# Re-basing the start values of the `added` and `term_made` semaphores in the attention stage, with every displayed wait on them

A Trainium2 kernel in raw Bass, reviewed for correctness before it was run.

## The reference

~~~python
import numpy as np
import jax
import jax.numpy as jnp
def _softmax(x, axis=-1):
    return jax.nn.softmax(x, axis=axis)
def _gelu(x):
    return jax.nn.gelu(x, approximate=True)
def _silu(x):
    return jax.nn.silu(x)
def _sigmoid(x):
    return jax.nn.sigmoid(x)
def _layernorm(x, axis=-1, eps=1e-5):
    m = jnp.mean(x, axis=axis, keepdims=True)
    v = jnp.var(x, axis=axis, keepdims=True)
    return (x - m) / jnp.sqrt(v + eps)
def _scatter_add(tgt, idx, src, axis=0):
    return tgt.at[idx].add(src)
def _segment_sum(src, seg, n):
    return jax.ops.segment_sum(src, seg, n)
kernel_name = 'mk_conv_preact_d2_conv_nchw192_3fbcc0'
def setup_inputs(seed: int = 0):
    np.random.seed(seed)
    _w = jnp.asarray
    def _rec_inputs():
        import jax
        import jax.numpy as jnp
        _gk = jax.random.key(seed)
        x = -0.0001476 + 0.9999 * jax.random.normal(jax.random.fold_in(_gk, 1), (64, 192, 56, 56), jnp.float32)
        return x
    x = _rec_inputs()
    def _L0_conv_setup():
        import math
        import jax, jax.numpy as jnp
        import numpy as np
        def _positionalencoding2d(d_model, height, width):
            pe = np.zeros((d_model, height, width), dtype=np.float32)
            dm = d_model // 2
            div_term = np.exp(np.arange(0.0, dm, 2.0) * -(math.log(10000.0) / dm))
            pos_w = np.arange(0.0, width)[:, None]
            pos_h = np.arange(0.0, height)[:, None]
            sw = np.sin(pos_w * div_term).T[:, None, :]
            cw = np.cos(pos_w * div_term).T[:, None, :]
            sh = np.sin(pos_h * div_term).T[:, :, None]
            ch = np.cos(pos_h * div_term).T[:, :, None]
            pe[0:dm:2] = np.repeat(sw, height, axis=1)
            pe[1:dm:2] = np.repeat(cw, height, axis=1)
            pe[dm::2] = np.repeat(sh, width, axis=2)
            pe[dm + 1::2] = np.repeat(ch, width, axis=2)
            return pe
        def _distance_tensor(k):
            i = np.arange(k, dtype=np.float32) + 0.5 - k / 2.0
            d = np.sqrt(i[:, None] ** 2 + i[None, :] ** 2)
            return d.astype(np.float32)
        B, DIM, H, W = (64, 192, 56, 56)
        K, FEMB, FORD = (55, 32, 64)
        key = jax.random.key(seed)
        ks = jax.random.split(key, 5)
        x = jax.random.normal(ks[0], (B, DIM, H, W), dtype=jnp.float32)
        z = jnp.asarray(_positionalencoding2d(FEMB, K, K))[None]
        distance_map = jnp.asarray(_distance_tensor(K))[None, None]
        fast, slow, target = (0.3, 1.5, 0.01)
        max_d, min_d = (math.log(target) / fast, math.log(target) / slow)
        deltas = (jnp.linspace(min_d, max_d, DIM, dtype=jnp.float32) / K)[None, :, None, None]
        s1 = 1.0 / math.sqrt(FEMB)
        s2 = 1.0 / math.sqrt(FORD)
        W1 = jax.random.normal(ks[1], (FORD, FEMB), dtype=jnp.float32) * s1
        W2 = jax.random.normal(ks[2], (FORD, FORD), dtype=jnp.float32) * s2
        W3 = jax.random.normal(ks[3], (DIM, FORD), dtype=jnp.float32) * s2
        b1 = jnp.zeros((FORD,), jnp.float32)
        b2 = jnp.zeros((FORD,), jnp.float32)
        f1 = jnp.ones((1, FORD, 1, 1), jnp.float32)
        f2 = jnp.ones((1, FORD, 1, 1), jnp.float32)
        shift = jnp.zeros((1, DIM, 1, 1), jnp.float32)
        bias = jax.random.normal(ks[4], (1, DIM, 1, 1), dtype=jnp.float32)
        return {'x': x, 'z': z, 'W1': W1, 'b1': b1, 'f1': f1, 'W2': W2, 'b2': b2, 'f2': f2, 'W3': W3, 'deltas': deltas, 'shift': shift, 'bias': bias, 'distance_map': distance_map}
    _L0_conv_all = _L0_conv_setup()
    _L0_conv_in = {k: v for k, v in _L0_conv_all.items() if k in ('z', 'W1', 'b1', 'f1', 'W2', 'b2', 'f2', 'W3', 'deltas', 'shift', 'bias', 'distance_map', )}
    del _L0_conv_all
    def _L1_conv_setup():
        import jax, jax.numpy as jnp
        import numpy as np
        B, C, N, M = (4, 192, 160, 160)
        HEADS, DH = (4, 32)
        HID = HEADS * DH
        NMEM = 4
        SCALE = DH ** (-0.5)
        def _rms(x, g):
            n = jnp.sqrt(jnp.sum(x * x, axis=1, keepdims=True))
            gshape = (1, -1) + (1,) * (x.ndim - 2)
            return x / jnp.maximum(n, 1e-12) * g.reshape(gshape) * jnp.sqrt(jnp.asarray(x.shape[1], x.dtype))
        def _axial_attn(q_ft, k_ft, v_map, rep, Wq, Wk, Wv, mem_kv, Wo, bo, gq, gk, gv):
            b = q_ft.shape[0]
            q = jnp.einsum('hdc,bcq->bhqd', Wq.reshape(HEADS, DH, -1), _rms(q_ft, gq))
            k = jnp.einsum('hdc,bck->bhkd', Wk.reshape(HEADS, DH, -1), _rms(k_ft, gk))
            v = jnp.einsum('hdc,bckr->bhkrd', Wv.reshape(HEADS, DH, -1), _rms(v_map, gv))
            v_sum = v.sum(axis=3)
            mem_k, mem_v = (mem_kv[0], mem_kv[1])
            s_k = jnp.einsum('bhqd,bhkd->bhqk', q, k) * SCALE
            s_m = jnp.einsum('bhqd,hjd->bhqj', q, mem_k) * SCALE
            mx = jnp.maximum(s_k.max(-1), s_m.max(-1))
            e_k = jnp.exp(s_k - mx[..., None])
            e_m = jnp.exp(s_m - mx[..., None])
            Z = e_m.sum(-1) + rep * e_k.sum(-1)
            out = (jnp.einsum('bhqj,hjd->bhqd', e_m, mem_v) + jnp.einsum('bhqk,bhkd->bhqd', e_k, v_sum)) / Z[..., None]
            out = out.transpose(0, 2, 1, 3).reshape(b, -1, HID)
            return jnp.einsum('ck,bqk->bcq', Wo, out) + bo[None, :, None]
        key = jax.random.key(seed)
        ks = jax.random.split(key, 8)
        std = 0.05
        return {'x': jax.random.normal(ks[0], (B, C, N, M), jnp.float32), 'gq': jnp.ones((C,), jnp.float32), 'gk': jnp.ones((C,), jnp.float32), 'gv': jnp.ones((C,), jnp.float32), 'Wq': jax.random.normal(ks[1], (HID, C), jnp.float32) * std, 'Wk': jax.random.normal(ks[2], (HID, C), jnp.float32) * std, 'Wv': jax.random.normal(ks[3], (HID, C), jnp.float32) * std, 'mem_kv': jax.random.normal(ks[4], (2, HEADS, NMEM, DH), jnp.float32), 'Wo': jax.random.normal(ks[5], (C, HID), jnp.float32) * std, 'bo': jnp.zeros((C,), jnp.float32), 'Wr': jax.random.normal(ks[6], (C, 2 * C), jnp.float32) * std}
    _L1_conv_all = _L1_conv_setup()
    _L1_conv_in = {k: v for k, v in _L1_conv_all.items() if k in ('gq', 'gk', 'gv', 'Wq', 'Wk', 'Wv', 'mem_kv', 'Wo', 'bo', 'Wr', )}
    del _L1_conv_all
    return {
        "x": x,
        "L0_conv_z": _L0_conv_in["z"],
        "L0_conv_W1": _L0_conv_in["W1"],
        "L0_conv_b1": _L0_conv_in["b1"],
        "L0_conv_f1": _L0_conv_in["f1"],
        "L0_conv_W2": _L0_conv_in["W2"],
        "L0_conv_b2": _L0_conv_in["b2"],
        "L0_conv_f2": _L0_conv_in["f2"],
        "L0_conv_W3": _L0_conv_in["W3"],
        "L0_conv_deltas": _L0_conv_in["deltas"],
        "L0_conv_shift": _L0_conv_in["shift"],
        "L0_conv_bias": _L0_conv_in["bias"],
        "L0_conv_distance_map": _L0_conv_in["distance_map"],
        "L1_conv_gq": _L1_conv_in["gq"],
        "L1_conv_gk": _L1_conv_in["gk"],
        "L1_conv_gv": _L1_conv_in["gv"],
        "L1_conv_Wq": _L1_conv_in["Wq"],
        "L1_conv_Wk": _L1_conv_in["Wk"],
        "L1_conv_Wv": _L1_conv_in["Wv"],
        "L1_conv_mem_kv": _L1_conv_in["mem_kv"],
        "L1_conv_Wo": _L1_conv_in["Wo"],
        "L1_conv_bo": _L1_conv_in["bo"],
        "L1_conv_Wr": _L1_conv_in["Wr"],
    }
def reference(x, L0_conv_z, L0_conv_W1, L0_conv_b1, L0_conv_f1, L0_conv_W2, L0_conv_b2, L0_conv_f2, L0_conv_W3, L0_conv_deltas, L0_conv_shift, L0_conv_bias, L0_conv_distance_map, L1_conv_gq, L1_conv_gk, L1_conv_gv, L1_conv_Wq, L1_conv_Wk, L1_conv_Wv, L1_conv_mem_kv, L1_conv_Wo, L1_conv_bo, L1_conv_Wr):
    import jax
    import jax.numpy as jnp
    def _L0_conv_ref(x, z, W1, b1, f1, W2, b2, f2, W3, deltas, shift, bias, distance_map):
        import math
        import jax, jax.numpy as jnp
        import numpy as np
        def _positionalencoding2d(d_model, height, width):
            pe = np.zeros((d_model, height, width), dtype=np.float32)
            dm = d_model // 2
            div_term = np.exp(np.arange(0.0, dm, 2.0) * -(math.log(10000.0) / dm))
            pos_w = np.arange(0.0, width)[:, None]
            pos_h = np.arange(0.0, height)[:, None]
            sw = np.sin(pos_w * div_term).T[:, None, :]
            cw = np.cos(pos_w * div_term).T[:, None, :]
            sh = np.sin(pos_h * div_term).T[:, :, None]
            ch = np.cos(pos_h * div_term).T[:, :, None]
            pe[0:dm:2] = np.repeat(sw, height, axis=1)
            pe[1:dm:2] = np.repeat(cw, height, axis=1)
            pe[dm::2] = np.repeat(sh, width, axis=2)
            pe[dm + 1::2] = np.repeat(ch, width, axis=2)
            return pe
        def _distance_tensor(k):
            i = np.arange(k, dtype=np.float32) + 0.5 - k / 2.0
            d = np.sqrt(i[:, None] ** 2 + i[None, :] ** 2)
            return d.astype(np.float32)
        h = jnp.einsum('bchw,oc->bohw', z, W1) + b1[None, :, None, None]
        h = jnp.sin(f1 * h)
        h = jnp.einsum('bchw,oc->bohw', h, W2) + b2[None, :, None, None]
        h = jnp.sin(f2 * h)
        k = jnp.einsum('bchw,oc->bohw', h, W3)
        decay = jnp.exp(-distance_map * jnp.abs(deltas))
        k = k * (decay + shift)
        B, C, H, W = x.shape
        Kh, Kw = (k.shape[-2], k.shape[-1])
        s = (H + Kh - 1, W + Kw - 1)
        xf = jnp.fft.rfft2(x, s)
        kf = jnp.fft.rfft2(k[0], s)
        y = jnp.fft.irfft2(xf * kf[None], s)
        y = y[..., Kh // 2:Kh // 2 + H, Kw // 2:Kw // 2 + W]
        return y + bias * x
    def _L1_conv_ref(x, gq, gk, gv, Wq, Wk, Wv, mem_kv, Wo, bo, Wr):
        import jax, jax.numpy as jnp
        import numpy as np
        B, C, N, M = (4, 192, 160, 160)
        HEADS, DH = (4, 32)
        HID = HEADS * DH
        NMEM = 4
        SCALE = DH ** (-0.5)
        def _rms(x, g):
            n = jnp.sqrt(jnp.sum(x * x, axis=1, keepdims=True))
            gshape = (1, -1) + (1,) * (x.ndim - 2)
            return x / jnp.maximum(n, 1e-12) * g.reshape(gshape) * jnp.sqrt(jnp.asarray(x.shape[1], x.dtype))
        def _axial_attn(q_ft, k_ft, v_map, rep, Wq, Wk, Wv, mem_kv, Wo, bo, gq, gk, gv):
            b = q_ft.shape[0]
            q = jnp.einsum('hdc,bcq->bhqd', Wq.reshape(HEADS, DH, -1), _rms(q_ft, gq))
            k = jnp.einsum('hdc,bck->bhkd', Wk.reshape(HEADS, DH, -1), _rms(k_ft, gk))
            v = jnp.einsum('hdc,bckr->bhkrd', Wv.reshape(HEADS, DH, -1), _rms(v_map, gv))
            v_sum = v.sum(axis=3)
            mem_k, mem_v = (mem_kv[0], mem_kv[1])
            s_k = jnp.einsum('bhqd,bhkd->bhqk', q, k) * SCALE
            s_m = jnp.einsum('bhqd,hjd->bhqj', q, mem_k) * SCALE
            mx = jnp.maximum(s_k.max(-1), s_m.max(-1))
            e_k = jnp.exp(s_k - mx[..., None])
            e_m = jnp.exp(s_m - mx[..., None])
            Z = e_m.sum(-1) + rep * e_k.sum(-1)
            out = (jnp.einsum('bhqj,hjd->bhqd', e_m, mem_v) + jnp.einsum('bhqk,bhkd->bhqd', e_k, v_sum)) / Z[..., None]
            out = out.transpose(0, 2, 1, 3).reshape(b, -1, HID)
            return jnp.einsum('ck,bqk->bcq', Wo, out) + bo[None, :, None]
        row_ft = x.mean(axis=3)
        col_ft = x.mean(axis=2)
        row_attn = _axial_attn(row_ft, col_ft, x.transpose(0, 1, 3, 2), N, Wq, Wk, Wv, mem_kv, Wo, bo, gq, gk, gv)
        col_attn = _axial_attn(col_ft, row_ft, x, M, Wq, Wk, Wv, mem_kv, Wo, bo, gq, gk, gv)
        Wr1, Wr2 = (Wr[:, :C], Wr[:, C:])
        out = jnp.einsum('dc,bcn->bdn', Wr1, row_attn)[:, :, :, None] + jnp.einsum('dc,bcm->bdm', Wr2, col_attn)[:, :, None, :]
        return out
    def _gn(v, G=32, eps=1e-5):
        B_, C_, H_, W_ = v.shape
        g = v.reshape(B_, G, C_ // G, H_, W_)
        m = jnp.mean(g, axis=(2, 3, 4), keepdims=True)
        s = jnp.var(g, axis=(2, 3, 4), keepdims=True)
        return ((g - m) / jnp.sqrt(s + eps)).reshape(v.shape)
    def _ln_c(v, eps=1e-6):
        m = jnp.mean(v, axis=1, keepdims=True)
        s = jnp.var(v, axis=1, keepdims=True)
        return (v - m) / jnp.sqrt(s + eps)
    def _ln_t(v, eps=1e-5):
        m = jnp.mean(v, axis=-1, keepdims=True)
        s = jnp.var(v, axis=-1, keepdims=True)
        return (v - m) / jnp.sqrt(s + eps)
    def _to_tokens(v):
        B_, C_, H_, W_ = v.shape
        return v.reshape(B_, C_, H_ * W_).transpose(0, 2, 1)
    def _from_tokens(t, like):
        B_, C_, H_, W_ = like.shape
        return t.transpose(0, 2, 1).reshape(B_, C_, H_, W_)
    x = x + _L0_conv_ref(_gn(x), L0_conv_z, L0_conv_W1, L0_conv_b1, L0_conv_f1, L0_conv_W2, L0_conv_b2, L0_conv_f2, L0_conv_W3, L0_conv_deltas, L0_conv_shift, L0_conv_bias, L0_conv_distance_map)
    x = x + _L1_conv_ref(_gn(x), L1_conv_gq, L1_conv_gk, L1_conv_gv, L1_conv_Wq, L1_conv_Wk, L1_conv_Wv, L1_conv_mem_kv, L1_conv_Wo, L1_conv_bo, L1_conv_Wr)
    return x
_drawn_inputs = setup_inputs
def setup_inputs(seed=0):
    import zlib
    import numpy as np
    out = dict(_drawn_inputs(seed))
    spreads = {'L0_conv_b1': (0.0, 0.1),
     'L0_conv_f1': (1.0, 0.2),
     'L0_conv_b2': (0.0, 0.1),
     'L0_conv_f2': (1.0, 0.2),
     'L0_conv_shift': (0.0, 0.1),
     'L1_conv_gq': (1.0, 0.6),
     'L1_conv_gk': (1.0, 0.6),
     'L1_conv_gv': (1.0, 0.6),
     'L1_conv_bo': (0.0, 1.29)}
    factors = {'L1_conv_Wq': 8.0,
     'L1_conv_Wk': 8.0,
     'L1_conv_Wv': 6.388,
     'L1_conv_mem_kv': 8.0,
     'L1_conv_Wo': 6.308}
    for name, (base, spread) in spreads.items():
        noise = np.random.default_rng([zlib.crc32(name.encode()), seed]).standard_normal(out[name].shape)
        drawn = base * np.exp(spread * noise) if base else spread * noise
        out[name] = jnp.asarray(drawn.astype(out[name].dtype))
    for name, factor in factors.items():
        out[name] = (out[name] * factor).astype(out[name].dtype)
    return out
~~~

## The kernel before

This version passed the check below.

Parts that the change does not touch are left out, as marked.

~~~python
from contextlib import ExitStack
import numpy as np
import concourse.bass as bass
from concourse import mybir
ALU = mybir.AluOpType
ACT = mybir.ActivationFunctionType
F32 = mybir.dt.float32
AX = mybir.AxisListType
B, C, H, W = 64, 192, 56, 56
KH = 55
MID = KH // 2
GROUPS, CG = 32, C // 32
FEMB, FORD = 32, 64
L = H + MID
U = L // 2 + 1
NE = 2 * W - 1
HB = B // 2
HALF = 64
KP = HALF + H
EPS = 1e-5
WP = 64
HC = C // 2
A_UNITS = [3, 3, 3, 3, 2, 2]
B_UNITS, B_MM = 6, 7
T_UNITS, T_MM = 8, 4
D_UNITS, D_BQ = 4, 8
# ... lines 27 to 50 left out
def filters(nc, d, khat):
    NPOS = KH * KH
    NCH = 7
    CH = NPOS // 7 + 1
    chunks = [(a, min(a + CH, NPOS)) for a in range(0, NPOS, CH)]
    PI = float(np.pi)
    INV2PI = float(np.float32(1 / (2 * np.pi)))
    ROUND = float(1.5 * 2 ** 23)
    TWO_PI_HI = 6.28125
    TWO_PI_LO = float(np.float32(2 * np.pi - 6.28125))
    PI_IN = 3.1415925
    JB = 5
    with ExitStack() as ctx:
        sb = lambda n, s: ctx.enter_context(nc.sbuf_tensor("f_" + n, s, F32))
        sem = lambda n: ctx.enter_context(nc.semaphore("f_" + n))
# ... lines 66 to 81 left out
        pnet = ctx.enter_context(nc.psum_tensor("f_pnet", [128, 2, 512], F32))
        pk = ctx.enter_context(nc.psum_tensor("f_pk", [128, 2, 512], F32))
        pf = ctx.enter_context(nc.psum_tensor("f_pf", [128, 2, 512], F32))
# ... lines 85 to 89 left out
        NB = KH // JB
        with nc.Block() as block:
# ... lines 92 to 115 left out
            LOADS = 14 * 16
# ... lines 117 to 173 left out
            @block.gpsimd
            def _(pool):
                lo = W - 1 - MID
                for a in range(3):
                    x = pool.memset(kf[:, a, 0:lo, :], 0.0)
                x.then_inc(zeroed, 1)
                for a in range(3):
                    x = pool.memset(kf[:, a, lo + KH:NE, :], 0.0)
                x.then_inc(zeroed, 1)
            @block.vector
# ... lines 184 to 228 left out
def convolution(nc, d, khat, x1, rsum, groups=GROUPS):
    IT = groups // 2
    CI = 2 * CG
    NA, NBU, NT, ND = len(A_UNITS) * CI, B_UNITS * CI, T_UNITS * CI, D_UNITS * CI
    RING = 4 * T_MM
    STAT_CH = {1: range(0, 11), 2: range(11, 22), 3: range(22, 32)}
    with ExitStack() as ctx:
        sb = lambda n, s: ctx.enter_context(nc.sbuf_tensor("c_" + n, s, F32))
        ps = lambda n: ctx.enter_context(nc.psum_tensor("c_" + n, [128, 2, 512], F32))
        sem = lambda n: ctx.enter_context(nc.semaphore("c_" + n))
# ... lines 239 to 267 left out
        with nc.Block() as block:
# ... lines 269 to 318 left out
            @block.gpsimd
            def _(pool):
                pool.memset(x[32:64, 0], 0.0).then_inc(cleared, 1)
                pool.memset(x[32:64, 1], 0.0).then_inc(cleared, 1)
                pool.memset(toep[32:64], 0.0).then_inc(cleared, 1)
                pool.wait_ge(cleared, 3)
                pool.memset(xn[:, :, :, W:WP], 0.0).then_inc(cleared, 1)
            @block.tensor
            def _(pe):
# ... lines 328 to 408 left out
            def _(act):
# ... lines 410 to 445 left out
                def channels(it, last):
                    for s in range(2):
                        forward_out(it, s * CG)
                        for c in range(CG):
# ... lines 450 to 457 left out
                            if c == CG - 2 and not (last and s == 1):
                                std(it * 2 + s + 2)
                act.sem_inc(a_act, 2)
                act.sem_inc(b_act, 2)
                act.sem_inc(t_act, 1)
                std(1)
                if IT > 1:
# ... lines 465 to 468 left out
            def _(dve):
# ... lines 470 to 542 left out
                def channels(it, last):
                    for s in range(2):
# ... lines 545 to 547 left out
                        for c in range(CG):
# ... lines 549 to 567 left out
                            for k in range(2):
                                square_sums(it, n, k)
                dve.sem_inc(a_dve, 2)
                dve.sem_inc(sq_summed, 1)
                dve.sem_inc(t_dve, 1)
                dve.sem_inc(d_dve, 2)
                dve.wait_ge(cleared, 4)
                dve.wait_ge(x_in[0], 32 * CG)
# ... lines 576 to 584 left out
def attention(nc, d, x1, rsum, y, images=B):
    HEADS, DH, NMEM, REP = 4, 32, 4, 160
    HID = HEADS * DH
    SCALE = DH ** -0.5
    PX = 2 * W
    BLOCKS = H * W // PX
    BC, BC_BLOCKS = 7, 4
    ROWS = BC_BLOCKS * PX // W
    KEYS = 68
    MEM = HALF
    N = ROWS * W
    FOURS = images // 4
    with ExitStack() as ctx:
        sb = lambda n, s: ctx.enter_context(nc.sbuf_tensor("t_" + n, s, F32))
        ps = lambda n, k=1: ctx.enter_context(nc.psum_tensor("t_" + n, [128, k, 512], F32))
        sem = lambda n: ctx.enter_context(nc.semaphore("t_" + n))
# ... lines 601 to 614 left out
        Q = sb("Q", [HID, 2, W])
        K = sb("K", [HID, 2, HEADS, KEYS])
        E = sb("E", [W, 2, HEADS, KEYS])
        zs = sb("zs", [W, 5, 2 * HEADS])
        ET_fsq = sb("ET_fsq", [128, 2 * HEADS * W])
        ET = ET_fsq[0:KEYS].rearrange("p (t h w) -> p t h w", t=2, h=HEADS)
        fsq = ET_fsq[0:HC, 0:4 * W].rearrange("p (m t w) -> p m t w", m=2, t=2)
        V = sb("V", [KEYS, 2, HID])
        O = Q
# ... lines 624 to 631 left out
        gmean = first[:, 1280:1280 + HC]
        var = first[:, 1376:1376 + 2 * B].rearrange("p (m b) -> p m b", m=2)
        bo = first[:, 1504:1506]
        wc = sb("wc", [HID, 2, C])
        bias = sb("bias", [HC, 2, 2])
        eye = sb("eye", [128, 128])
        ones = sb("ones", [128, 128])
        pn, pbc, pcs, pq, psc, pt = ps("pn"), ps("pbc", 2), ps("pcs"), ps("pq"), ps("psc", 2), ps("pt")
        names = """w_in k_in v_in sum_in cleared scaled gm_mm tots gm_copy v1 v2 v3 v4 v5 v6 wc_mm wc_made
            sqd n2_mm n_sqrt n_max n_inv spread_made bc_mm weighted cs_mm cs_made row_made col_made fetched
            f_made fsq_made fn_mm fn_sqrt fn_max fn_inv qk_mm qk_made s_mm mx_made s_sub e_made z_k z_m z_made z_inv
            e_norm t_mm et_made v_mm v_made o_mm o_made term_mm term_made row_added added v_ready rows_in""".split()
        S = {n: sem(n) for n in names}
        x_in = [sem(f"x_in{k}") for k in range(4)]
        stored = [sem(f"stored{k}") for k in range(4)]
        def wait(eng, name, value):
            if not (isinstance(value, int) and value <= 0):
                eng.wait_ge(S[name], value)
        def schedule(eng, step):
            step(0, -1, True, False, False)
            step(0, 0, True, True, False)
            passes = (images - 2) // 4
            if passes:
                with eng.Fori(0, passes) as it:
                    for j in range(1, 5):
                        step(it, j, True, True, True)
            for j in range(4 * passes + 1, images + 1):
                step(0, j, j + 1 < images, j < images, True)
        with nc.Block() as block:
            @block.sync
            def _(sp):
                for dst, src, s in (
                        (wq[:], d["WqT"], "w_in"), (wk[:], d["WkT"], "w_in"), (wv[:], d["WvT"], "w_in"),
                        (wo, d["Wo"], "w_in"), (wr, d["WrT"], "w_in"), (bo, d["bo"], "w_in"),
                        (gains[:], d["gains"], "w_in"), (eye[:], d["k_eye"], "w_in"), (gmean, d["k_gmean"], "w_in")):
                    sp.dma_start(dst, src).then_inc(S[s], 16)
                for m in range(2):
                    for dst, a in ((sums, 0), (squares, 1)):
                        sp.dma_start(dst[:, m], rsum[HC * m:HC * m + HC, a]).then_inc(S["sum_in"], 16)
                sp.wait_ge(S["cleared"], 4)
                for t in range(2):
                    for j in range(3):
                        for h in range(HEADS):
                            sp.dma_start(K[DH * h:DH * h + DH, t, h, W + NMEM * j:W + NMEM * j + NMEM],
                                         d["mem_kT"][h]).then_inc(S["k_in"], 16)
                    sp.dma_start(V[MEM:MEM + NMEM, t, :], d["mem_v"]).then_inc(S["v_in"], 16)
                def where(four, k):
                    return HB * (k // 2) + four * 2 + k % 2
                def load(four, k):
                    sp.dma_start(x[:, k], x1[where(four, k)].rearrange("(m p) h w -> p m h w", p=HC))\
                        .then_inc(x_in[k], 16)
                def store(four, k):
                    sp.dma_start(y[where(four, k)].rearrange("(m p) h w -> p m h w", p=HC), x[:, k])\
                        .then_inc(stored[k], 16)
                for k in range(4):
                    if k == 2:
                        sp.wait_ge(S["tots"], 2)
                    load(0, k)
                fours = FOURS
                if fours > 1:
                    with sp.Fori(0, fours - 1) as it:
                        for k in range(4):
                            sp.wait_ge(S["added"], it * 4 + k + 2)
                            store(it, k)
                            sp.wait_ge(stored[k], it * 16 + 16)
                            load(it + 1, k)
                for k in range(4):
                    sp.wait_ge(S["added"], (fours - 1) * 4 + k + 2)
                    store(fours - 1, k)
                for k in range(4):
                    sp.wait_ge(stored[k], 16 * fours)
            @block.gpsimd
            def _(pool):
                pool.sem_inc(S["added"], 1)
                pool.memset(K[:], 0.0).then_inc(S["cleared"], 1)
                pool.memset(ones[:], 1.0).then_inc(S["cleared"], 1)
                pool.memset(bias[:], 0.0).then_inc(S["cleared"], 1)
                pool.memset(V[:], 0.0).then_inc(S["cleared"], 1)
                def step(it, j, norms, weigh, attend):
                    if attend:
                        i, slot = it * 4 + (j - 1), (j - 1) % 4
                        wait(pool, "term_made", i + 1)
                        nc.gpsimd.tensor_tensor(
                            x[:, slot], x[:, slot],
                            term[:, slot % 2, 0].rearrange("p m (h a) -> p m h a", a=1).broadcast_to([HC, 2, H, W]), ALU.add)\
                            .then_inc(S["row_added"], 1)
                        wait(pool, "row_added", i + 1)
                        nc.gpsimd.tensor_tensor(
                            x[:, slot], x[:, slot],
                            term[:, slot % 2, 1].rearrange("p m (a w) -> p m a w", a=1).broadcast_to([HC, 2, H, W]), ALU.add)\
                            .then_inc(S["added"], 1)
                schedule(pool, step)
            @block.tensor
            def _(pe):
                def before():
                    pe.wait_ge(S["w_in"], 9 * 16)
                    pe.wait_ge(S["cleared"], 4)
                    pe.wait_ge(S["tots"], 2)
                    pe.matmul(pq[0:HC, 0, 0:4 * B], gmean, tot.rearrange("p a m b -> p (a m b)"),
                              start=True, stop=True).then_inc(S["gm_mm"], 1)
                    for t in range(2):
                        for m in range(2):
                            pe.matmul(psc[0:HID, t, 0:C], wo[:, m, :], wr[:, m, t, :], start=(m == 0), stop=(m == 1))
                    for o in range(2):
                        for t in range(2):
                            for m in range(2):
                                mm = pe.matmul(pt[0:HC, 0, o:o + 1], wr[:, m, t, HC * o:HC * o + HC], bo[:, m:m + 1],
                                               start=(t + m == 0), stop=(t + m == 2))
                    mm.then_inc(S["wc_mm"], 1)
                    pe.wait_ge(S["scaled"], 3)
                    pe.wait_ge(S["wc_made"], 3)
                    pe.wait_ge(S["gm_copy"], 1)
                    pe.wait_ge(S["k_in"], 16 * 24)
                    pe.wait_ge(S["v_in"], 16 * 2)
                def colsum(i, slot, m):
                    wait(pe, "cs_made", i * 2 + m)
                    for g in range(H // ROWS):
                        mm = pe.matmul(pcs[0:HC, 0, 0:N], eye[0:HC, 0:HC],
                                       x[:, slot, m, ROWS * g:ROWS * g + ROWS, :].rearrange("p h w -> p (h w)"),
                                       start=(g == 0), stop=(g == H // ROWS - 1))
                    mm.then_inc(S["cs_mm"], 1)
                def bc(n, j, g):
                    wait(pe, "weighted", n * BC + (g - 1))
                    pe.matmul(pbc[0:HC, (j + g) % 2, 0:N], ones[0:PX, 0:HC],
                              spread[:, BC_BLOCKS * g:BC_BLOCKS * g + BC_BLOCKS, :].rearrange("p a b -> p (a b)"),
                              start=True, stop=True).then_inc(S["bc_mm"], 1)
                def norms2(i, b0, b1):
                    for b in range(b0, b1):
                        for m in range(2):
                            mm = pe.matmul(pn[0:PX, 0, b:b + 1], sq[:, m, PX * b:PX * b + PX], ones[0:HC, 0:1],
                                           start=(m == 0), stop=(m == 1))
                    if b1 == BLOCKS:
                        mm.then_inc(S["n2_mm"], 1)
                def step(it, j, norms, weigh, attend):
                    n, i = it * 4 + j, it * 4 + (j - 1)
                    k = j % 4
                    if weigh:
                        wait(pe, "spread_made", n + 1)
                        bc(n, j, 0)
                        bc(n, j, 1)
                    if attend:
                        wait(pe, "fsq_made", i + 1)
                        for m in range(2):
                            mm = pe.matmul(pt[0:HID, 0, 0:2 * W], ones[0:HC, :], fsq[:, m].rearrange("p t w -> p (t w)"),
                                           start=(m == 0), stop=(m == 1))
                        mm.then_inc(S["fn_mm"], 1)
                        for a, w in enumerate((wq, wk)):
                            for m in range(2):
                                mm = pe.matmul(pqk(a), w[:, m, :], feat[:, m].rearrange("p t w -> p (t w)"),
                                               start=(m == 0), stop=(m == 1))
                        mm.then_inc(S["qk_mm"], 1)
                    if weigh:
                        bc(n, j, 2)
                        bc(n, j, 3)
                        colsum(n, k, 0)
                    if attend:
                        wait(pe, "qk_made", i * 5 + 5)
                        wait(pe, "term_made", i)
                        for t in range(2):
                            mm = pe.matmul(psc[0:W, t, 0:HEADS * KEYS], Q[:, t, :],
                                           K[:, 1 - t].rearrange("p h j -> p (h j)"), start=True, stop=True)
                        mm.then_inc(S["s_mm"], 1)
                        wait(pe, "v_ready", i + 1)
                        for t in range(2):
                            for m in range(2):
                                mm = pe.matmul(pq[0:W, 0, HID * t:HID * t + HID], vfeat[:, m, 1 - t, :], wv[:, m, :],
                                               start=(m == 0), stop=(m == 1))
                        mm.then_inc(S["v_mm"], 1)
                    if weigh:
                        for g in range(4, BC):
                            bc(n, j, g)
                        colsum(n, k, 1)
                    if norms:
                        wait(pe, "sqd", n * 2 + 4)
                        wait(pe, "n_sqrt", n + 1)
                        norms2(n + 1, 0, BLOCKS // 2 - 1)
                    if attend:
                        wait(pe, "e_norm", i + 1)
                    if norms:
                        norms2(n + 1, BLOCKS // 2 - 1, BLOCKS // 2)
                    if attend:
                        for t in range(2):
                            for h in range(HEADS):
                                a = (t * HEADS + h) * W
                                mm = pe.transpose(pt[0:KEYS, 0, a:a + W], E[:, t, h, :], eye[0:W, 0:W])
                        mm.then_inc(S["t_mm"], 1)
                    if norms:
                        norms2(n + 1, BLOCKS // 2, BLOCKS)
                    if attend:
                        wait(pe, "et_made", i + 1)
                        wait(pe, "v_made", i + 1)
                        for h in range(HEADS):
                            for t in range(2):
                                mm = pe.matmul(psc[DH * h:DH * h + DH, 0, W * t:W * t + W], V[:, t, DH * h:DH * h + DH],
                                               ET[:, t, h, :], start=True, stop=True)
                        mm.then_inc(S["o_mm"], 1)
                        wait(pe, "o_made", i + 1)
                        for t in range(2):
                            for m in range(2):
                                a = (t * 2 + m) * W
                                mm = pe.matmul(psc[0:HC, 1, a:a + W], wc[:, t, HC * m:HC * m + HC], O[:, t, :],
                                               start=True, stop=True)
                        mm.then_inc(S["term_mm"], 1)
                def pqk(a):
                    return pq[0:HID, 0, 2 * W * (a + 1):2 * W * (a + 2)]
                before()
                schedule(pe, step)
            @block.scalar
            def _(act):
                def before():
                    act.wait_ge(S["v4"], 1)
                    nc.scalar.activation(stat[:, 1], var, ACT.Sqrt).then_inc(S["v5"], 1)
                    act.wait_ge(S["wc_mm"], 1)
                    for t in range(2):
                        nc.scalar.activation(wc[:, t, :], psc[0:HID, t, 0:C], ACT.Copy).then_inc(S["wc_made"], 1)
                    act.wait_ge(S["cleared"], 3)
                    nc.scalar.activation(bias[:, 0, :], pt[0:HC, 0, 0:2], ACT.Copy).then_inc(S["wc_made"], 1)
                def step(it, j, norms, weigh, attend):
                    n, i = it * 4 + j, it * 4 + (j - 1)
                    k = (j + 1) % 4
                    if attend:
                        wait(act, "fn_mm", i + 1)
                        nc.scalar.activation(fn[:], pt[0:HID, 0, 0:2 * W], ACT.Sqrt).then_inc(S["fn_sqrt"], 1)
                    if norms:
                        act.wait_ge(x_in[k], it * 16 + 16 * ((j + 1) // 4 + 1))
                        wait(act, "fetched", n + 2)
                        wait(act, "n2_mm", n + 1)
                        for m in range(2):
                            nc.scalar.activation(sq[:, m, :], x[:, k, m].rearrange("p h w -> p (h w)"),
                                                 ACT.Square, bias=cols[:, k, 1, m:m + 1],
                                                 scale=cols[:, k, 3, m:m + 1]).then_inc(S["sqd"], 1)
                    if attend:
                        wait(act, "v_mm", i + 1)
                        nc.scalar.activation(V[0:W].rearrange("p t c -> p (t c)"), pq[0:W, 0, 0:2 * HID], ACT.Copy)\
                            .then_inc(S["v_made"], 1)
                        wait(act, "s_sub", i + 1)
                        nc.scalar.activation(E[:], E[:], ACT.Exp, scale=SCALE).then_inc(S["e_made"], 1)
                        wait(act, "t_mm", i + 1)
                        nc.scalar.activation(ET_fsq[0:KEYS], pt[0:KEYS, 0, 0:2 * HEADS * W],
                                             ACT.Copy).then_inc(S["et_made"], 1)
                    if norms:
                        wait(act, "n2_mm", n + 2)
                        nc.scalar.activation(nrm[:], pn[0:PX, 0, 0:BLOCKS], ACT.Sqrt).then_inc(S["n_sqrt"], 1)
                    if attend:
                        wait(act, "o_mm", i + 1)
                        nc.scalar.activation(O[:].rearrange("p t w -> p (t w)"), psc[0:HID, 0, 0:2 * W], ACT.Copy)\
                            .then_inc(S["o_made"], 1)
                before()
                schedule(act, step)
            @block.vector
            def _(dve):
                def before():
                    dve.wait_ge(S["w_in"], 9 * 16)
                    root = float(C) ** 0.5
                    for j, w in enumerate((wq, wk, wv)):
                        for m in range(2):
                            ins = nc.vector.tensor_scalar(w[:, m, :], w[:, m, :], gains[:, j, m:m + 1], root,
                                                          ALU.mult, ALU.mult)
                        ins.then_inc(S["scaled"], 1)
                    dve.wait_ge(S["sum_in"], 64)
                    for a in range(2):
                        for m in range(2):
                            ins = nc.vector.reduce_sum(
                                tot[:, a, m, :].rearrange("p (g q) -> p g q", g=2),
                                (sums, squares)[a][:, m].rearrange("p g h q -> p g q h"), AX.X)
                        ins.then_inc(S["tots"], 1)
                    both = lambda a: a.rearrange("p m b -> p (m b)")
                    dve.wait_ge(S["gm_mm"], 1)
                    nc.vector.tensor_scalar(both(stat[:, 2]), pq[0:HC, 0, 0:2 * B], -1.0, None, ALU.mult)\
                        .then_inc(S["v1"], 1)
                    dve.wait_ge(S["v1"], 1)
                    nc.vector.tensor_tensor(both(stat[:, 3]), both(stat[:, 2]), both(stat[:, 2]), ALU.mult)\
                        .then_inc(S["v2"], 1)
                    dve.wait_ge(S["v2"], 1)
                    nc.vector.tensor_tensor(both(var), pq[0:HC, 0, 2 * B:4 * B], both(stat[:, 3]), ALU.subtract)\
                        .then_inc(S["gm_copy"], 1)
                    dve.wait_ge(S["gm_copy"], 1)
                    nc.vector.tensor_scalar(var, var, 0.0, EPS, ALU.max, ALU.add).then_inc(S["v4"], 1)
                    dve.wait_ge(S["v5"], 1)
                    nc.vector.reciprocal(stat[:, 3], stat[:, 1]).then_inc(S["v3"], 1)
                    dve.wait_ge(S["v3"], 1)
                    nc.vector.tensor_scalar(stat[:, 0], stat[:, 3], 1.0 / W, None, ALU.mult).then_inc(S["v6"], 1)
                    nc.vector.tensor_tensor(stat[:, 1], stat[:, 2], stat[:, 3], ALU.mult).then_inc(S["v6"], 1)
                    dve.wait_ge(S["v6"], 2)
                def step(it, j, norms, weigh, attend):
                    n, i = it * 4 + j, it * 4 + (j - 1)
                    k, slot, ahead = j % 4, (j - 1) % 4, (j + 1) % 4
                    def place(offset):
                        r = (j + offset) % 4
                        return r // 2, it * 2 + ((j + offset) // 4 * 2 + r % 2)
                    def weigh_bank(g):
                        wait(dve, "bc_mm", n * BC + (g + 1))
                        for m in range(2):
                            ins = nc.vector.scalar_tensor_tensor(
                                xw[:, m, ROWS * g:ROWS * g + ROWS, :].rearrange("p h w -> p (h w)"),
                                x[:, k, m, ROWS * g:ROWS * g + ROWS, :].rearrange("p h w -> p (h w)"),
                                cols[:, k, 2, m:m + 1], pbc[0:HC, (j + g) % 2, 0:N], ALU.add, ALU.mult)
                        ins.then_inc(S["weighted"], 1)
                    def column_sums(m):
                        wait(dve, "cs_mm", n * 2 + (m + 1))
                        nc.vector.reduce_sum(raw[:, m, 1, :], pcs[0:HC, 0, 0:N].rearrange("p (r w) -> p w r", r=ROWS),
                                             AX.X).then_inc(S["cs_made"], 1)
                    if attend:
                        wait(dve, "cs_made", i * 2 + 2)
                        wait(dve, "col_made", i * 2 + 2)
                        for m in range(2):
                            ins = nc.vector.tensor_scalar(feat[:, m], raw[:, m], cols[:, slot, 0, m:m + 1],
                                                          cols[:, slot, 1, m:m + 1], ALU.mult, ALU.add)
                        ins.then_inc(S["f_made"], 1)
                        wait(dve, "f_made", i + 1)
                        nc.vector.tensor_tensor(fsq, feat[:], feat[:], ALU.mult).then_inc(S["fsq_made"], 1)
                        for m in range(2):
                            ins = nc.vector.tensor_scalar(vfeat[:, m], vraw[:, m], cols[:, slot, 3, m:m + 1], None,
                                                          ALU.mult)
# ... lines 946 to 961 left out
                        nc.vector.reciprocal(fn[:], fn[:]).then_inc(S["fn_inv"], 1)
                        wait(dve, "fn_inv", i + 1)
                        wait(dve, "qk_mm", i + 1)
                        nc.vector.tensor_tensor(Q[:].rearrange("p t w -> p (t w)"), pq[0:HID, 0, 2 * W:4 * W],
                                                fn[:], ALU.mult).then_inc(S["qk_made"], 1)
                        for h in range(HEADS):
                            r = slice(DH * h, DH * h + DH)
                            nc.vector.tensor_tensor(K[r, :, h, 0:W],
                                                    pq[r, 0, 4 * W:6 * W].rearrange("p (t w) -> p t w", t=2),
                                                    fn[r, :].rearrange("p (t w) -> p t w", t=2), ALU.mult)\
                                .then_inc(S["qk_made"], 1)
                    if weigh:
                        weigh_bank(2)
                        weigh_bank(3)
                        column_sums(0)
                    if attend:
                        wait(dve, "s_mm", i + 1)
                        scores = psc[0:W, :, 0:HEADS * KEYS].rearrange("p t (h j) -> p t h j", h=HEADS)
                        over = lambda z: z.rearrange("p (t h o) -> p t h o", t=2, o=1).broadcast_to([W, 2, HEADS, KEYS])
                        nc.vector.reduce_max(zs[:, 0, :].rearrange("p (t h) -> p t h", t=2), scores, AX.X)\
                            .then_inc(S["mx_made"], 1)
                        wait(dve, "mx_made", i + 1)
                        nc.vector.tensor_tensor(E[:], scores, over(zs[:, 0, :]), ALU.subtract).then_inc(S["s_sub"], 1)
                    if weigh:
                        for g in range(4, BC):
                            weigh_bank(g)
                        column_sums(1)
                        wait(dve, "weighted", n * BC + BC)
                        if attend:
                            wait(dve, "v_mm", i + 1)
                        nc.vector.reduce_sum(vraw[:, 0, 0, :], xw[:, 0], AX.X).then_inc(S["col_made"], 0 + 1)
                    if attend:
                        wait(dve, "e_made", i + 1)
                        th = lambda z: z.rearrange("p (t h) -> p t h", t=2)
                        nc.vector.reduce_sum(th(zs[:, 1, :]), E[:, :, :, 0:W], AX.X).then_inc(S["z_k"], 1)
                        nc.vector.reduce_sum(th(zs[:, 2, :]), E[:, :, :, KEYS - NMEM:KEYS], AX.X).then_inc(S["z_m"], 1)
                        wait(dve, "z_m", i + 1)
                        nc.vector.scalar_tensor_tensor(zs[:, 3, :], zs[:, 1, :], float(REP), zs[:, 2, :],
                                                       ALU.mult, ALU.add).then_inc(S["z_made"], 1)
                        wait(dve, "z_made", i + 1)
                        nc.vector.reciprocal(zs[:, 4, :], zs[:, 3, :]).then_inc(S["z_inv"], 1)
                        wait(dve, "z_inv", i + 1)
                        nc.vector.tensor_tensor(E[:], E[:], over(zs[:, 4, :]), ALU.mult).then_inc(S["e_norm"], 1)
                    if weigh:
                        nc.vector.reduce_sum(vraw[:, 1, 0, :], xw[:, 1], AX.X).then_inc(S["row_made"], 1)
                        nc.vector.reduce_sum(vraw[:, 0, 1, :], xw[:, 0].rearrange("p h w -> p w h"), AX.X)\
                            .then_inc(S["row_made"], 1)
                    if norms:
                        wait(dve, "n_sqrt", n + 2)
                        nc.vector.tensor_scalar(nrm[:], nrm[:], 1e-12, None, ALU.max).then_inc(S["n_max"], 1)
                        wait(dve, "n_max", n + 2)
                        nc.vector.reciprocal(nrm[:], nrm[:]).then_inc(S["n_inv"], 1)
                        wait(dve, "n_inv", n + 2)
                        nc.vector.tensor_tensor(
                            spread[:], eye[0:PX, 0:PX].rearrange("p (a q) -> p a q", a=1).broadcast_to([PX, BLOCKS, PX]),
                            nrm[:].rearrange("p (b a) -> p b a", a=1).broadcast_to([PX, BLOCKS, PX]), ALU.mult)\
                            .then_inc(S["spread_made"], 1)
                    if weigh:
                        nc.vector.reduce_sum(vraw[:, 1, 1, :], xw[:, 1].rearrange("p h w -> p w h"), AX.X)\
                            .then_inc(S["col_made"], 1)
                    if attend:
                        wait(dve, "term_mm", i + 1)
                        wait(dve, "added", i)
                        nc.vector.tensor_tensor(
                            term[:, slot % 2],
                            psc[0:HC, 1, 0:4 * W].rearrange("p (t m w) -> p t m w", t=2, m=2),
                            bias[:].rearrange("p t (m o) -> p t m o", o=1).broadcast_to([HC, 2, 2, W]), ALU.add)\
                            .then_inc(S["term_made"], 1)
                before()
                schedule(dve, step)
def laid_out(a):
    t = {n.split("conv_")[-1]: np.asarray(v) for n, v in a.items()}
    out = {
        "x": t["x"].reshape(2, HB, C, H, W).transpose(2, 0, 3, 1, 4),
        "z": t["z"].reshape(FEMB, KH * KH),
        "W1T": t["W1"].T, "W2T": t["W2"].T, "W3T": t["W3"].T,
        "distance_map": t["distance_map"].reshape(KH, KH),
    }
    for n in ("b1", "f1", "b2", "f2"):
        out[n] = t[n].reshape(FORD, 1)
    for n in ("deltas", "shift", "bias"):
        out[n] = t[n].reshape(1, C)
    halves = lambda a: np.moveaxis(a.reshape((2, HC) + a.shape[1:]), 0, 1)
    for n in ("Wq", "Wk", "Wv"):
        out[n + "T"] = halves(t[n].T)
    out["Wo"], out["bo"] = halves(t["Wo"]), halves(t["bo"])
    out["WrT"] = halves(t["Wr"].reshape(C, 2, C).transpose(2, 1, 0))
    out["gains"] = halves(np.stack([t["gq"], t["gk"], t["gv"]], axis=1)).transpose(0, 2, 1)
    out["mem_kT"] = t["mem_kv"][0].transpose(0, 2, 1)
    out["mem_v"] = t["mem_kv"][1].transpose(1, 0, 2).reshape(t["mem_kv"].shape[2], -1)
    return out
def program(nc, d, y):
    khat = nc.dram_tensor("khat", (C, 3, NE * U), F32, kind="Internal").ap()
    x1 = nc.dram_tensor("x1", (B, C, H, W), F32, kind="Internal").ap()
    rsum = nc.dram_tensor("rsum", (C, 2, 2, H, HB), F32, kind="Internal").ap()
    filters(nc, d, khat)
    convolution(nc, d, khat, x1, rsum)
    attention(nc, d, x1, rsum, y)
def kernel(**inputs):
    import concourse.bacc as bacc
    from concourse.bass_utils import run_bass_kernel_spmd
    nc = bacc.Bacc("TRN2", target_bir_lowering=False, num_devices=1)
    arrays, d = {}, {}
    for name, a in {**laid_out(inputs), **constants()}.items():
        arrays[f"in_{name}"] = np.ascontiguousarray(a)
        d[name] = nc.dram_tensor(f"in_{name}", a.shape, F32, kind="ExternalInput").ap()
    y = nc.dram_tensor("out", (B, C, H, W), F32, kind="ExternalOutput").ap()
    program(nc, d, y)
    return run_bass_kernel_spmd(nc, [arrays], core_ids=[0]).results[0]["out"]
~~~

## The change

The attention stage starts `added` at 2 instead of 1 and `term_made` at 1 instead of 0, and each wait on the two is raised by the same amount. The order between engines is meant to stay as it was. The waits inside the hardware loop never compare against zero, and on TensorE and VectorE they use the value `i + 1` that neighbouring waits in the same step already use.

~~~diff
--- before.py
+++ after.py
@@ -690,28 +690,28 @@
                 fours = FOURS
                 if fours > 1:
                     with sp.Fori(0, fours - 1) as it:
                         for k in range(4):
-                            sp.wait_ge(S["added"], it * 4 + k + 2)
+                            sp.wait_ge(S["added"], it * 4 + k + 3)
                             store(it, k)
                             sp.wait_ge(stored[k], it * 16 + 16)
                             load(it + 1, k)
                 for k in range(4):
-                    sp.wait_ge(S["added"], (fours - 1) * 4 + k + 2)
+                    sp.wait_ge(S["added"], (fours - 1) * 4 + k + 3)
                     store(fours - 1, k)
                 for k in range(4):
                     sp.wait_ge(stored[k], 16 * fours)
             @block.gpsimd
             def _(pool):
-                pool.sem_inc(S["added"], 1)
+                pool.sem_inc(S["added"], 2)
                 pool.memset(K[:], 0.0).then_inc(S["cleared"], 1)
                 pool.memset(ones[:], 1.0).then_inc(S["cleared"], 1)
                 pool.memset(bias[:], 0.0).then_inc(S["cleared"], 1)
                 pool.memset(V[:], 0.0).then_inc(S["cleared"], 1)
                 def step(it, j, norms, weigh, attend):
                     if attend:
                         i, slot = it * 4 + (j - 1), (j - 1) % 4
-                        wait(pool, "term_made", i + 1)
+                        wait(pool, "term_made", i + 2)
                         nc.gpsimd.tensor_tensor(
                             x[:, slot], x[:, slot],
                             term[:, slot % 2, 0].rearrange("p m (h a) -> p m h a", a=1).broadcast_to([HC, 2, H, W]), ALU.add)\
                             .then_inc(S["row_added"], 1)
@@ -785,9 +785,9 @@
                         bc(n, j, 3)
                         colsum(n, k, 0)
                     if attend:
                         wait(pe, "qk_made", i * 5 + 5)
-                        wait(pe, "term_made", i)
+                        wait(pe, "term_made", i + 1)
                         for t in range(2):
                             mm = pe.matmul(psc[0:W, t, 0:HEADS * KEYS], Q[:, t, :],
                                            K[:, 1 - t].rearrange("p h j -> p (h j)"), start=True, stop=True)
                         mm.then_inc(S["s_mm"], 1)
@@ -879,8 +879,9 @@
                 before()
                 schedule(act, step)
             @block.vector
             def _(dve):
+                dve.sem_inc(S["term_made"], 1)
                 def before():
                     dve.wait_ge(S["w_in"], 9 * 16)
                     root = float(C) ** 0.5
                     for j, w in enumerate((wq, wk, wv)):
@@ -1020,9 +1021,9 @@
                         nc.vector.reduce_sum(vraw[:, 1, 1, :], xw[:, 1].rearrange("p h w -> p w h"), AX.X)\
                             .then_inc(S["col_made"], 1)
                     if attend:
                         wait(dve, "term_mm", i + 1)
-                        wait(dve, "added", i)
+                        wait(dve, "added", i + 1)
                         nc.vector.tensor_tensor(
                             term[:, slot % 2],
                             psc[0:HC, 1, 0:4 * W].rearrange("p (t m w) -> p t m w", t=2, m=2),
                             bias[:].rearrange("p t (m o) -> p t m o", o=1).broadcast_to([HC, 2, 2, W]), ALU.add)\
~~~

## The check

The check is the build for the chip, then a run in the instruction-level simulator with its race detector on. The run must end, and the outputs must be finite and agree with the reference within bounds. The ways it can end:

A. it passes
B. a data race: two accesses to the same memory (SBUF, PSUM or DRAM) that nothing orders, a PSUM bank conflict among them
C. a semaphore race: a wait that different increments can meet, or an increment or clear that is not ordered with a wait and can change what the wait sees
D. deadlock or hang: instructions wait on each other for ever, whether the build finds the cycle, the simulator stops, or the run times out
E. NaN or inf turns up in an output or on the way
F. wrong values: finite, but they differ from the reference by more than the check allows
G. a read of memory that was never written or still holds another tile's data, or an access out of bounds
H. the build refuses the kernel: no space, an operand or instruction that the hardware rules do not allow, or a check of the builder such as low-precision accumulation
I. the chip stops the program with an error

## The review, before the run

The change adds no data access, buffer or bank. It can only fail through semaphore arithmetic, so each wait is restated as "how many real completions does it require".

**`term_made`.** The only displayed producer of real counts is the VectorE `tensor_tensor` into `term[:, slot % 2]`, one per image. `dve.sem_inc(S["term_made"], 1)` now runs before `before()`, so after image i's term the value is i + 2.
- GpSimd waits for `i + 2`, which is i + 1 terms, including its own image. The old wait was `i + 1` from zero.
- TensorE waits for `i + 1` before it writes scores to `psc`, which is i terms, so the previous image's read of `psc[0:HC, 1, ...]` is over. The old wait was `i` from zero.
- At i = 0 TensorE needs 1. The unconditional first VectorE instruction provides it, so there is no cycle.

**`added`.** The start value is 2, and each image's second GpSimd add gives 1. After image i the value is i + 3.
- `store(it, k)` waits for `it * 4 + k + 3` with i = 4·it + k, which is exactly that image's add.
- The tail waits for `(fours - 1) * 4 + k + 3`. With `FOURS` = 16 the largest is 60 + 3 + 3 = 66, and the final value is 2 + 64 = 66.
- VectorE waits for `i + 1` before it overwrites `term[:, slot % 2]`, which is i − 1 adds, so image i − 2, the last reader of that half, is done. Images 0 and 1 need 1 and 2, both met by the start value. Image 2 needs 3, which is image 0's add. The old pair, start 1 and wait `i`, required the same i − 1.

**Trips.** `passes` = 62 // 4 = 15. The loop covers i = 0 to 59 with j = 1 to 4, and the unrolled tail j = 61 to 64 covers i = 60 to 63. The two leading steps have `attend` False and touch neither semaphore. `slot` follows i mod 4 in both forms, and the parity of `slot % 2` agrees with i. `wait()` skips integers that are zero or less, and no changed value falls there.

**Deadlock.** Per image the chain is term matmul, VectorE term, two GpSimd adds, store. VectorE runs at most two terms ahead of the adds, as before. Storing and reloading a slot still depends only on that slot's own add.

**Semaphore race.** All displayed increments of `term_made` come from VectorE, and all of `added` from GpSimd. In each case the start increment is first in program order, ahead of any completion increment. The passing convolution stage uses the same idiom, `dve.sem_inc(a_dve, 2)` and `dve.sem_inc(t_dve, 1)`, so neither an increment of 2 nor one issued by VectorE is new. A leftover or late clear of a reused semaphore would already have threatened those calls and the old `pool.sem_inc`.

**Data hazards.**
- `x[:, slot]`: the GpSimd adds still follow the image's term, and the store follows the second add. Safe.
- `term`: two halves, with the same distance as before. Safe.
- `psc`: TensorE still follows the VectorE read of the previous term. Safe.
- `row_added` keeps its zero base, and its increments and wait are unchanged. Safe.

**Build and numerics.** Loop wait expressions differ only in constants. VectorE and TensorE now reuse `i + 1`. GpSimd needs one more distinct value per trip, up to `it * 4 + 5`, which is a small register cost. No arithmetic on data changes.

**Least trust.** VectorE lines 946 to 961 are not displayed. A wait there on `added` or `term_made` left at the old base would be one completion too weak. The surrounding code suggests that they signal `v_ready`, fetch `cols`, weigh the first banks and clamp `fn`, none of which needs these two semaphores. The TensorE, ScalarE, GpSimd and sync programs of this stage are displayed whole, and every wait on either name there was moved.

Chances: A 94%, B 1.5%, C 2%, D 1%, E 0.2%, F 0.5%, G 0.3%, H 0.4%, I 0.1%.

Forecast: A

## The result

The version passed the check.

## Which parts matter

Each of these was run through the same check:

- the change without its part at lines 694 to 694 (from `sp.wait_ge(S["added"], it * 4 + k + 2)`) of the kernel before: failed with a data race ("RaceCondition: Single-core race (core 0) / READ(t_x) without proper synchronization with prior op WRITE(t_x) that updates t_x_in0 to 16, but this READ only waited on t_x_in0 >= 0. Both are SDMA packets (numbered per (queue, engine) ring, over the whole run, in the order their producers registered them): prior is packets on HWDGE queue of SP (qSPDynamicHW) engines 0,1,2,3,4,5,6,7,8,9,10,11,12,13,14,15 (#1979 on engine 0); current is packets on HWDGE queue of SP (qSPDynamicHW) engines 0,1,2,3,4,5,6,7,8,9,10,11,12,13,14,15 (#1983 on engine 0): same ring (en")
- the change without its part at lines 699 to 699 (from `sp.wait_ge(S["added"], (fours - 1) * 4 + k + 2)`) of the kernel before: failed with a data race ("RaceCondition: Single-core race (core 0) / WRITE(t_x) without proper synchronization with prior op READ(t_x) that updates t_stored0 to 256, but this WRITE only waited on t_stored0 >= 240. The prior op is SDMA packets on HWDGE queue of SP (qSPDynamicHW) engines 0,1,2,3,4,5,6,7,8,9,10,11,12,13,14,15 (#2103 on engine 0). / Prior Instruction I-8790 :  SP DMACopy wait:S[t_added]>=62 out=[dt.float32@out_set+18063360:[[3136, 96], [301056, 2], [1, 3136]]] in=[dt.float32@t_x_set:[[25088, 96], [3136, 2], [1, 3136]]] queue=qSPDynamicHW mode=Copy oob_is_err=True cce")
- the change without its part at lines 883 to 1024 (from `def before():`) of the kernel before: deadlocked ("DeadlockException: Deadlock detected! / simulate(): machine quiescent with 40 timeline(s) still parked — deadlock: /   core 0 I-10072: parked on SemWait { wait: SyncWait { sync_type: semaphore, id: 195, ant_name: Some("t_v_mm"), wait_mode: sem_ge_reg, wait_value: None, wait_reg: Some("Activation_tmp_10054") }, receive_overhead_ns: 8 }")

## Why

The change moves two zero points. A wait keeps its meaning only if its threshold rises by exactly what its semaphore's start value rises. The full version passed with the race detector on, and three runs with a part left out show what happens when the two fall out of step.

**Stores in the loop.** `added` starts at 2 and gains 1 per image, so it reads i + 3 after image i. `sp.wait_ge(S["added"], it * 4 + k + 3)` with i = 4·it + k therefore needs that image's own second add. With the old `it * 4 + k + 2`, the threshold at it = 0, k = 0 is 2, which the start value already meets. The store then has nothing linking it to the load of its slot. The run reported a read of `t_x` that "only waited on t_x_in0 >= 0" where the load updates `t_x_in0` to 16.

**Stores after the loop.** `(fours - 1) * 4 + k + 3` gives 63 to 66, and the final value is 2 + 64 = 66. With the old threshold the store of image 60 waits for 62, which is 60 adds, so images 0 to 59 are done and image 60 need not be. The run's prior instruction is a store with "wait:S[t_added]>=62". The clashing write had waited only on `t_stored0 >= 240`, that is, 15 earlier stores of that slot. The printed text does not name the write. In the code, no load follows the last store, so the GpSimd add of image 60 fits.

**Start value of `term_made`.** In TensorE's step, the wait `wait(pe, "term_made", i + 1)` comes before the scores (`s_mm`), the values (`v_mm`) and the term matmuls (`term_mm`). In VectorE's step, the wait on `s_mm` comes first and the wait on `term_mm` later. The instruction that increments `term_made` comes last. At i = 0 (it = 0, j = 1) TensorE needs 1, and `dve.sem_inc(S["term_made"], 1)` supplies it before any step.

Without that increment, TensorE waits for VectorE's term, and VectorE waits for TensorE's scores. That run deadlocked, and the one waiter in the printed text is ScalarE on `t_v_mm`, which TensorE would issue only after its blocked wait. The left-out part also returned VectorE's wait to `wait(dve, "added", i)`. That can only weaken a wait, so the missing increment explains the deadlock.

**Halves of `term`.** With start 2, `wait(dve, "added", i + 1)` needs i − 1 adds, so image i − 2, the last reader of `term[:, slot % 2]`, is finished. The threshold `i` would need only i − 2 adds, so this wait would no longer cover that reader; up to image 61 another path still would, since VectorE's wait on `n_sqrt` in the same step follows the load of image i + 2, which follows the store of image i − 2. Not run by itself, since the deadlock hid it.

**GpSimd's read of `term`.** `wait(pool, "term_made", i + 2)` needs i + 1 real terms, including its own image's. The old `i + 1` would let the add start before its term is written. Not run.

**Start value of `added`.** Left at 1, the final count would be 65 and the last store's wait for 66 could never be met. Not run.

**Not settled.** No run isolates TensorE's wait on `term_made`. At the old `i` it would need one term fewer. Whether `qk_made`, which VectorE posts later in its own program order, would still protect the `psc` read is not shown. The single full run also does not show whether the change alters speed.

## On a chip

The pass covers the simulator's timing, and no run on a chip is shown. The PSUM page of the Trainium skill says that an increment carried by a sequencer instruction does not signal completion of earlier engine work; by the code that does no harm here, because both start increments come first in their programs and announce no data. Whether the real engines, at their own rates, keep the same margins rests on the waits and the program order in the code.

## The review in hindsight

The forecast was right. The deciding step was to restate each wait as "how many real completions does it require", with the start value subtracted, and compare it with the old pair.

The runs bear out three of its counts. "`store(it, k)` waits for `it * 4 + k + 3`", exactly that image's add: one less gave a race in the loop. The tail's wait for `(fours - 1) * 4 + k + 3`: one less gave a race there too, at its first store. "At i = 0 TensorE needs 1. The unconditional first VectorE instruction provides it": without that part the program deadlocked.

It also said in advance that a wait left at the old base would be "one completion too weak", which is how both store runs failed. Its least trusted place, lines 946 to 961, raised no fault in the passing run.

No real flaw stands out. It did not ask whether TensorE's `term_made` wait is needed beside `qk_made`, but the forecast did not depend on that.

## What to carry to other kernels

When a semaphore's start value is raised, list every wait on it in every engine, loop body and loop tail, and subtract the start value to get the real completions each one needs. A wait left at the old threshold is too weak by the amount of the raise: here by one completion, which gave a data race in the loop and another in the tail. Raised waits without the matching start increment can close a cycle on the first image, and the tool may then print a waiter on some third semaphore, so trace back to the engine that should have signalled it.
